# A change to a kernel

A Trainium2 kernel in raw Bass. Each change is traced through the code before it is run; then its result is given, and at the end why.

## The inputs

The reference program's inputs, by name, type and shape:

~~~text
r_feat_index: int32 [512, 39]
L0_rec_feat_value: float32 [512, 39]
L0_rec_emb_table: float32 [125000, 16]
L0_rec_linear_w: float32 [624, 1]
L0_rec_linear_b: float32 [1]
L0_rec_conv_w1: float32 [128, 39, 39]
L0_rec_conv_b1: float32 [128]
L0_rec_conv_w2: float32 [128, 64, 39]
L0_rec_conv_b2: float32 [128]
L0_rec_deep_w1: float32 [624, 400]
L0_rec_deep_b1: float32 [400]
L0_rec_bn_g1: float32 [400]
L0_rec_bn_b1: float32 [400]
L0_rec_deep_w2: float32 [400, 400]
L0_rec_deep_b2: float32 [400]
L0_rec_bn_g2: float32 [400]
L0_rec_bn_b2: float32 [400]
L0_rec_out_w: float32 [593, 1]
L0_rec_out_b: float32 [1]
~~~

## The kernel

This version passes the check below.

~~~python
import concourse.bass as bass
from concourse import mybir
from contextlib import ExitStack
BATCH, FIELDS, DIM, VOCAB = 512, 39, 16, 125000
H1, H2 = 128, 128
NEXT = H1 // 2
HIDDEN = 400
FLAT = FIELDS * DIM
BN_EPS = 1e-5
ROWS = 64
BLOCKS = BATCH // ROWS
TOK = DIM * ROWS
BANK = 512
CHUNKS = TOK // BANK
HALF_F = (FIELDS + 1) // 2
FLAT_FIELDS = [7, 7, 6]
FLAT_ROWS = [DIM * n for n in FLAT_FIELDS]
FLAT_TILES = [(q, half, DIM * min(n, FIELDS - HALF_F * half - 7 * q))
              for half in range(2) for q, n in enumerate(FLAT_FIELDS)]
OFFSETS = [[3 * t + 1, 3 * t + 2, 3 * t + 3] for t in range(6)] + [[19, FIELDS]]
L1_TILES = len(OFFSETS)
L2_PAIRS = FIELDS // 2
TAIL = L2_PAIRS
L2_ORDER = [TAIL] + list(range(L2_PAIRS))
L2_TILES = len(L2_ORDER)
PER_STEP = L1_TILES + L2_TILES
RING = 9
SPLIT_RING = 7
L1_SPLIT = [1, 3, 5]
L2_SPLIT = [TAIL, 0, 2, 4, 6, 8, 10, 12, 14, 16, 18]
POOL_LOW = {1: [1, 5], 2: [2, 6, 10, 14, 18]}
SPLITS_PER_STEP = len(L1_SPLIT) + len(L2_SPLIT)
assert PER_STEP % RING == 0 and SPLITS_PER_STEP % SPLIT_RING == 0
L1_SEQ = [(1, t) for t in range(L1_TILES)]
L2_SEQ = [(2, t) for t in L2_ORDER]
SEQ = L1_SEQ + L2_SEQ + L1_SEQ + (L1_SEQ + L2_SEQ) * (BLOCKS - 2) + L2_SEQ
HID_K = 100
HID_T = HIDDEN // HID_K
def is_split(tile):
    layer, t = tile
    return t in (L1_SPLIT if layer == 1 else L2_SPLIT)
def rows_of(tile):
    layer, t = tile
    return FIELDS * len(OFFSETS[t]) if layer == 1 else NEXT if t == TAIL else 128
def splits_before(s):
    return sum(is_split(x) for x in SEQ[:s])
def on_pool(tile):
    return tile[1] in POOL_LOW[tile[0]]
def loads_landed(s):
    return 16 * (s // RING + 1)
def first_of_l1(j):
    return [0, PER_STEP][j] if j < 2 else PER_STEP + L1_TILES + PER_STEP * (j - 2)
def first_of_l2(j):
    return L1_TILES if j == 0 else first_of_l1(j + 1) + (L1_TILES if j < BLOCKS - 1 else 0)
def build(nc, idx, emb, lin_w, lin_b, w1a, w1b, b1, w2, b2, dw1, db1, g1, be1, dw2, db2, g2, be2,
          ow_lin, ow_hi, ow_h2, ow_y, ob, out):
    F32, F32R, I32 = mybir.dt.float32, mybir.dt.float32r, mybir.dt.int32
    ALU, ACT, AX = mybir.AluOpType, mybir.ActivationFunctionType, mybir.AxisListType
    xs = nc.dram_tensor("xs_scratch", [BLOCKS * 2 * FIELDS, TOK], F32).ap()
    def xs_rows(row, groups, group_stride, n, row_stride):
        return bass.AP(xs.tensor, row * TOK, [[group_stride * TOK, groups], [row_stride * TOK, n], [1, TOK]])
    ctx = ExitStack()
    with ctx:
        def sb(name, shape, dt=F32):
            return ctx.enter_context(nc.sbuf_tensor(name, shape, dt))
        def ps(name, shape, dt=F32):
            return ctx.enter_context(nc.psum_tensor(name, shape, dt))
        def sem(name):
            return ctx.enter_context(nc.semaphore(name))
        idx_raw = sb("idx_raw", [128, BLOCKS, HALF_F], I32)
        idx_wrap = sb("idx_wrap", [128, BLOCKS, HALF_F], F32)
        idx_all = sb("idx_all", [128, BLOCKS, HALF_F], I32)
        idx_cur = sb("idx_cur", [128, HALF_F], I32)
        G = sb("G", [128, HALF_F * DIM])
        ident = sb("ident", [128, 128])
        flatT = sb("flatT", [FLAT_ROWS[0], len(FLAT_FIELDS), 2, BATCH])
        xT = sb("xT", [FLAT_ROWS[0], len(FLAT_FIELDS), 2, ROWS])
        ring = sb("ring", [128, RING, TOK])
        zh = sb("zh", [128, SPLIT_RING, TOK], F32R)
        zl = sb("zl", [128, SPLIT_RING, TOK], F32R)
        xa = sb("xa", [3 * FIELDS, TOK])
        hi = sb("hi", [128, TOK])
        h2s = sb("h2s", [128, TOK])
        hi_sum = sb("hi_sum", [128, BATCH])
        h2_sum = sb("h2_sum", [128, BATCH])
        w1s = sb("w1s", [3 * FIELDS, L1_TILES, H1])
        w1b_sb = sb("w1b_sb", [3 * FIELDS, L1_TILES, H1])
        w2s = sb("w2s", [128, L2_TILES, H2])
        w1h = sb("w1h", [3 * FIELDS, len(L1_SPLIT), H1], F32R)
        w1l = sb("w1l", [3 * FIELDS, len(L1_SPLIT), H1], F32R)
        w2h = sb("w2h", [128, len(L2_SPLIT), H2], F32R)
        w2l = sb("w2l", [128, len(L2_SPLIT), H2], F32R)
        b1_sb = sb("b1_sb", [H1, 1])
        b1_dup = sb("b1_dup", [128, 1])
        b2_sb = sb("b2_sb", [H2, 1])
        dw1_sb = sb("dw1_sb", [FLAT_ROWS[0], len(FLAT_TILES), HIDDEN])
        dw2_sb = sb("dw2_sb", [HID_K, HID_T, HIDDEN])
        vec = sb("vec", [HID_K, 6, HID_T])
        lw_sb = sb("lw_sb", [FLAT_ROWS[0], len(FLAT_TILES)])
        lb_sb = sb("lb_sb", [1, 1])
        pre = sb("pre", [HID_K, HID_T, BATCH])
        act = sb("act", [HID_K, HID_T, BATCH])
        stats = sb("stats", [HID_K, HID_T, 6])
        mv = sb("mv", [HID_K, HID_T, 2])
        bn = sb("bn", [HID_K, 8, HID_T])
        scale = sb("scale", [HID_K, 2, HID_T])
        shift = sb("shift", [HID_K, 2, HID_T])
        ow_lin_sb = sb("ow_lin_sb", [1, 1])
        ow_hi_sb = sb("ow_hi_sb", [128, 1])
        ow_h2_sb = sb("ow_h2_sb", [H2, 1])
        ow_y_sb = sb("ow_y_sb", [HID_K, HID_T])
        ob_sb = sb("ob_sb", [1, 1])
        lin = sb("lin", [1, BATCH])
        res = sb("res", [1, BATCH])
        p_h1 = ps("p_h1", [H1, TOK])
        p_h2 = ps("p_h2", [H2, TOK])
        p_n = ps("p_n", [128, TOK])
        p_t = ps("p_t", [128, BANK])
        p_e = ps("p_e", [128, BANK])
        p_d = [p_t, p_e]
        s_idx = sem("s_idx")
        s_clamp = sem("s_clamp")
        s_w = sem("s_w")
        s_small = sem("s_small")
        s_ident = sem("s_ident")
        s_cur = sem("s_cur")
        s_gather = sem("s_gather")
        s_sym = sem("s_sym")
        s_wh = sem("s_wh")
        s_wl = sem("s_wl")
        s_tp = sem("s_tp")
        s_te = sem("s_te")
        s_xs = sem("s_xs")
        s_load = [sem(f"s_load{r}") for r in range(RING)]
        s_xa = sem("s_xa")
        s_xa_free = sem("s_xa_free")
        s_z = sem("s_z")
        s_zh = sem("s_zh")
        s_free = [sem(f"s_free{r}") for r in range(RING)]
        s_parts = sem("s_parts")
        s_n = sem("s_n")
        s_n_free = sem("s_n_free")
        s_x = sem("s_x")
        s_l1 = sem("s_l1")
        s_l2 = sem("s_l2")
        s_hi = sem("s_hi")
        s_hi_sum = sem("s_hi_sum")
        s_h2 = sem("s_h2")
        s_h2_sum = sem("s_h2_sum")
        s_dp = sem("s_dp")
        s_pre = sem("s_pre")
        s_bn = sem("s_bn")
        s_eps = sem("s_eps")
        s_root = sem("s_root")
        s_coef = sem("s_coef")
        s_act = sem("s_act")
        s_lin_p = sem("s_lin_p")
        s_lin = sem("s_lin")
        s_acc = sem("s_acc")
        s_res = sem("s_res")
        s_out = sem("s_out")
        s_past = sem("s_past")
        def own_wait(eng, semaphore, value):
            eng.wait_ge(semaphore, value)
            eng.sem_inc(s_past, 1)
        block = ctx.enter_context(nc.Block())
        XS_WRITES = 2 * 4
        SMALL = 16 * (4 + 2 * len(FLAT_TILES) + 1 + 6 + 6)
        LAG = 6
        T_AT = 6
        T0_AT = 13
        GATHERS_AHEAD, GATHERS_L1 = 12, 18
        LOW_BEHIND = 2
        H1_SUM = 3
        H2_OUT, H2_SUM = 2, 6
        DEEP1_AT = (0, 3, 6, 9)
        DEEP2_AT = (7, 9, 11, 13)
        def steps(eng, step):
            with eng.Fori(0, BLOCKS - 4) as k:
                step(1, k)
            for j in range(BLOCKS - 3, BLOCKS):
                step(j, 0)
        @block.sync
        def _(sp):
            sp.dma_start(idx_raw[:, :, :], idx).then_inc(s_idx, 16)
            sp.dma_start(w1s[:, 0:6, :], w1a[:, 0:6, :]).then_inc(s_w, 16)
            sp.dma_start(w1s[0:78, 6, :], w1a[0:78, 6, :]).then_inc(s_w, 16)
            sp.dma_start(w1b_sb[:, 0:6, :], w1b[:, 0:6, :]).then_inc(s_w, 16)
            sp.dma_start(w1b_sb[0:39, 6, :], w1b[0:39, 6, :]).then_inc(s_w, 16)
            sp.dma_start(w2s[:, 0:L2_PAIRS, :], w2[0:128 * L2_PAIRS, :].rearrange("(t p) o -> p t o", p=128)).then_inc(s_w, 16)
            for half in range(2):
                sp.dma_start(w2s[NEXT * half:NEXT * (half + 1), TAIL, :], w2[128 * L2_PAIRS:, :]).then_inc(s_w, 16)
            sp.dma_start(b1_sb[:, :], b1).then_inc(s_small, 16)
            for half in range(2):
                sp.dma_start(b1_dup[NEXT * half:NEXT * (half + 1), :], b1[0:NEXT, :]).then_inc(s_small, 16)
            sp.dma_start(b2_sb[:, :], b2).then_inc(s_small, 16)
            row = 0
            for n, (_, _, r) in enumerate(FLAT_TILES):
                sp.dma_start(dw1_sb[0:r, n, :], dw1[row:row + r, :]).then_inc(s_small, 16)
                sp.dma_start(lw_sb[0:r, n:n + 1], lin_w[row:row + r, :]).then_inc(s_small, 16)
                row += r
            sp.dma_start(dw2_sb[:, :, :], dw2.rearrange("(t p) o -> p t o", p=HID_K)).then_inc(s_small, 16)
            for n, v in enumerate((db1, g1, be1, db2, g2, be2)):
                sp.dma_start(vec[:, n, :], v).then_inc(s_small, 16)
            for dst, src in ((lb_sb, lin_b), (ow_lin_sb, ow_lin), (ow_h2_sb, ow_h2),
                             (ow_y_sb, ow_y), (ob_sb, ob)):
                sp.dma_start(dst[:, :], src).then_inc(s_small, 16)
            sp.dma_start(ow_hi_sb[NEXT:128, :], ow_hi).then_inc(s_small, 16)
            def load_tiles(j, k, layer):
                row = (j + k) * 2 * FIELDS
                if layer == 1:
                    own_wait(sp, s_xs, 16 * XS_WRITES * (j + 1 + k))
                    own_wait(sp, s_xa_free, j + 1 + k)
                    sp.dma_start(xa[:, :], xs_rows(row, 3, 0, FIELDS, 1)).then_inc(s_xa, 16)
                seq0 = first_of_l1(j) if layer == 1 else first_of_l2(j)
                for n, (_, t) in enumerate(L1_SEQ if layer == 1 else L2_SEQ):
                    s = seq0 + n
                    slot = s % RING
                    if s >= RING:
                        own_wait(sp, s_free[slot], s // RING + PER_STEP // RING * k)
                    if layer == 1:
                        offs = OFFSETS[t]
                        rows = xs_rows(row + offs[0], len(offs), offs[1] - offs[0], FIELDS, 1)
                    else:
                        rows = xs_rows(row + 2 * t, 1 if t == TAIL else 2, 1, NEXT, 0)
                    sp.dma_start(ring[0:rows_of((layer, t)), slot, :], rows).then_inc(s_load[slot], 16)
            load_tiles(0, 0, 1)
            load_tiles(0, 0, 2)
            load_tiles(1, 0, 1)
            def step(j, k):
                if j + 1 < BLOCKS:
                    load_tiles(j + 1, k, 1)
                load_tiles(j, k, 2)
            steps(sp, step)
            sp.wait_ge(s_res, 1)
            sp.dma_start(out.rearrange("b o -> o b"), res[:, :]).then_inc(s_out, 16)
            sp.wait_ge(s_out, 16)
        @block.gpsimd
        def _(pool):
            def indices(j, k):
                if j:
                    own_wait(pool, s_tp, j + k)
                nc.gpsimd.tensor_copy(idx_cur[:, :], idx_all[:, bass.ds(j + k, 1), :].rearrange("p a f -> p (a f)")).then_inc(s_cur, 1)
                own_wait(pool, s_cur, j + 1 + k)
            def gather(fields):
                for f in fields:
                    nc.gpsimd.indirect_dma_start(
                        G[:, DIM * f:DIM * (f + 1)], None, emb[:, :],
                        bass.IndirectOffsetOnAxis(idx_cur[:, f:f + 1], 0)).then_inc(s_gather, 16)
            def low_part(s, k):
                q = splits_before(s)
                own_wait(pool, s_zh, q + 1 + SPLITS_PER_STEP * k)
                slot, part, r = s % RING, q % SPLIT_RING, rows_of(SEQ[s])
                nc.gpsimd.tensor_tensor(zl[0:r, part, :], ring[0:r, slot, :],
                                        zh[0:r, part, :].bitcast(F32), ALU.subtract).then_inc(s_free[slot], 1)
            def low_parts(j, k, layer, lows, fields=()):
                seq0 = first_of_l1(j) if layer == 1 else first_of_l2(j)
                for m, t in enumerate(lows):
                    low_part(seq0 + (L1_SEQ if layer == 1 else L2_SEQ).index((layer, t)), k)
                    gather(fields[len(fields) * m // len(lows):len(fields) * (m + 1) // len(lows)])
            low1, low2 = POOL_LOW[1], POOL_LOW[2]
            all_fields = list(range(HALF_F))
            ahead, then, rest = all_fields[:GATHERS_AHEAD], all_fields[GATHERS_AHEAD:GATHERS_L1], all_fields[GATHERS_L1:]
            pool.wait_ge(s_clamp, 3)
            indices(0, 0)
            gather(range(HALF_F))
            nc.gpsimd.memset(ident[:, :], 0.0).then_inc(s_ident, 1)
            pool.wait_ge(s_ident, 1)
            nc.gpsimd.affine_select(out=ident[:, :], in_=ident[:, :], compare_op=ALU.not_equal, fill=1.0,
                                    base=0, pattern=[[-1, 128]], channel_multiplier=1).then_inc(s_ident, 1)
            indices(1, 0)
            gather(all_fields[:12])
            low_parts(0, 0, 1, low1, all_fields[12:])
            indices(2, 0)
            low_parts(0, 0, 2, low2[:3], all_fields)
            low_parts(0, 0, 2, low2[3:4])
            indices(3, 0)
            low_parts(0, 0, 2, low2[4:], ahead[:4])
            low_parts(1, 0, 1, low1, ahead[4:])
            def step(j, k):
                early, late = j < BLOCKS - 2, j < BLOCKS - 3
                if j + 1 < BLOCKS:
                    low_parts(j + 1, k, 1, low1, then if early else [])
                low_parts(j, k, 2, low2[:1], rest if early else [])
                low_parts(j, k, 2, low2[1:2])
                if late:
                    indices(j + 3, k)
                    gather(ahead[:3])
                low_parts(j, k, 2, low2[2:], ahead[3:] if late else [])
            steps(pool, step)
        @block.vector
        def _(dve):
            nc.vector.sem_inc(s_xa_free, 1)
            dve.wait_ge(s_idx, 16)
            nc.vector.tensor_scalar(idx_wrap[:, :, :], idx_raw[:, :, :], 0.0, float(VOCAB), ALU.is_lt, ALU.mult).then_inc(s_clamp, 1)
            dve.wait_ge(s_clamp, 1)
            nc.vector.tensor_tensor(idx_wrap[:, :, :], idx_wrap[:, :, :], idx_raw[:, :, :], ALU.add).then_inc(s_clamp, 1)
            dve.wait_ge(s_clamp, 2)
            nc.vector.tensor_scalar(idx_all[:, :, :], idx_wrap[:, :, :], 0.0, float(VOCAB - 1), ALU.max, ALU.min).then_inc(s_clamp, 1)
            dve.wait_ge(s_w, 7 * 16)
            nc.vector.tensor_tensor(w1s[:, 0:6, :], w1s[:, 0:6, :], w1b_sb[:, 0:6, :], ALU.add).then_inc(s_sym, 1)
            nc.vector.tensor_tensor(w1s[0:39, 6, :], w1s[0:39, 6, :], w1b_sb[0:39, 6, :], ALU.add).then_inc(s_sym, 1)
            dve.wait_ge(s_wh, 1)
            dve.wait_ge(s_sym, 2)
            for n, t in enumerate(L1_SPLIT):
                nc.vector.tensor_tensor(w1l[:, n, :], w1s[:, t, :], w1h[:, n, :].bitcast(F32), ALU.subtract)
            for n, t in enumerate(L2_SPLIT):
                last = nc.vector.tensor_tensor(w2l[:, n, :], w2s[:, t, :], w2h[:, n, :].bitcast(F32), ALU.subtract)
            last.then_inc(s_wl, 1)
            def low_part(s, k):
                q = splits_before(s)
                dve.wait_ge(s_zh, q + 1 + SPLITS_PER_STEP * k)
                slot, part, r = s % RING, q % SPLIT_RING, rows_of(SEQ[s])
                if SEQ[s] == (2, TAIL):
                    nc.vector.tensor_tensor(zh[NEXT:128, part, :], ring[0:NEXT, slot, :],
                                            zh[0:NEXT, part, :].bitcast(F32), ALU.subtract).then_inc(s_free[slot], 1)
                else:
                    nc.vector.tensor_tensor(zl[0:r, part, :], ring[0:r, slot, :],
                                            zh[0:r, part, :].bitcast(F32), ALU.subtract).then_inc(s_free[slot], 1)
            def products(j, k, layer, extras=()):
                if layer == 1:
                    dve.wait_ge(s_xa, 16 * (j + 1) + 16 * k)
                else:
                    dve.wait_ge(s_n, j + 1 + k)
                seq0 = first_of_l1(j) if layer == 1 else first_of_l2(j)
                tiles = L1_SEQ if layer == 1 else L2_SEQ
                for n, tile in enumerate(tiles):
                    s = seq0 + n
                    slot, r = s % RING, rows_of(tile)
                    dve.wait_ge(s_load[slot], loads_landed(s) + 16 * PER_STEP // RING * k)
                    by = (xa if layer == 1 else p_n)[0:r, :]
                    nc.vector.tensor_tensor(ring[0:r, slot, :], by, ring[0:r, slot, :], ALU.mult).then_inc(s_z, 1)
                    if n >= LOW_BEHIND and is_split(tiles[n - LOW_BEHIND]) and not on_pool(tiles[n - LOW_BEHIND]):
                        low_part(s - LOW_BEHIND, k)
                    for work in [w for at, w in extras if at == n]:
                        work()
                dve.wait_ge(s_z, seq0 + len(tiles) + PER_STEP * k)
                nc.vector.sem_inc(s_xa_free if layer == 1 else s_n_free, 1)
            def sum_d(dst, src, j, k):
                return nc.vector.tensor_reduce(dst[:, bass.ds(ROWS * j + ROWS * k, ROWS)],
                                               src.rearrange("p (d b) -> p b d", d=DIM), AX.X, ALU.add)
            def sum_h2(j, k):
                dve.wait_ge(s_h2, j + 1 + k)
                sum_d(h2_sum[:, :], h2s[:, :], j, k).then_inc(s_h2_sum, 1)
            def sum_hi(j, k):
                dve.wait_ge(s_hi, j + 1 + k)
                sum_d(hi_sum[NEXT:128, :], hi[NEXT:128, :], j, k).then_inc(s_hi_sum, 1)
            count = [0]
            def chain(ins):
                count[0] += 1
                ins.then_inc(s_bn, 1)
                dve.wait_ge(s_bn, count[0])
            def statistics(layer, t):
                dve.wait_ge(s_pre, layer * HID_T + t + 1)
                chain(nc.vector.bn_stats(stats[:, t, :], pre[:, t, :]))
                chain(nc.vector.bn_aggr(mv[:, t, :], stats[:, t, :]))
            def add_eps(layer):
                nc.vector.tensor_scalar(bn[:, 0, :], mv[:, :, 1], BN_EPS, None, ALU.add).then_inc(s_eps, 1)
            def coefficients(layer):
                dve.wait_ge(s_root, layer + 1)
                chain(nc.vector.reciprocal(bn[:, 2, :], bn[:, 1, :]))
                chain(nc.vector.tensor_tensor(bn[:, 3, :], bn[:, 0, :], bn[:, 2, :], ALU.mult))
                chain(nc.vector.tensor_tensor(bn[:, 4, :], bn[:, 3, :], bn[:, 1, :], ALU.add))
                chain(nc.vector.tensor_scalar(bn[:, 5, :], bn[:, 4, :], 0.5, None, ALU.mult))
                chain(nc.vector.reciprocal(bn[:, 6, :], bn[:, 5, :]))
                chain(nc.vector.tensor_tensor(scale[:, layer, :], bn[:, 6, :], vec[:, 3 * layer + 1, :], ALU.mult))
                chain(nc.vector.tensor_tensor(bn[:, 7, :], mv[:, :, 0], scale[:, layer, :], ALU.mult))
                nc.vector.tensor_tensor(shift[:, layer, :], vec[:, 3 * layer + 2, :], bn[:, 7, :], ALU.subtract).then_inc(s_coef, 1)
            products(0, 0, 1)
            products(0, 0, 2, [(H1_SUM, lambda: sum_hi(0, 0))])
            products(1, 0, 1)
            def step(j, k):
                if j + 1 < BLOCKS:
                    products(j + 1, k, 1)
                extras = [(H2_SUM, lambda: sum_h2(j - 1, k)), (H1_SUM, lambda: sum_hi(j, k))]
                if j == BLOCKS - 2:
                    extras += [(n + LAG + 1, lambda t=t: statistics(0, t)) for t, n in enumerate(DEEP1_AT)]
                    extras += [(17, lambda: add_eps(0))]
                    extras += [(18, lambda: (dve.wait_ge(s_small, SMALL), coefficients(0)))]
                if j == BLOCKS - 1:
                    extras += [(n + LAG, lambda t=t: statistics(1, t)) for t, n in enumerate(DEEP2_AT[:-1])]
                products(j, k, 2, extras)
            steps(dve, step)
            statistics(1, HID_T - 1)
            add_eps(1)
            coefficients(1)
            sum_h2(BLOCKS - 1, 0)
        @block.tensor
        def _(pe):
            def transposes(j, k):
                own_wait(pe, s_gather, 16 * HALF_F * (j + 1 + k))
                if j:
                    own_wait(pe, s_te, j + k)
                for q, r in enumerate(FLAT_ROWS):
                    last = nc.tensor.transpose(p_t[0:r, 128 * q:128 * (q + 1)],
                                               G[:, FLAT_ROWS[0] * q:FLAT_ROWS[0] * q + r], ident[:, :])
                last.then_inc(s_tp, 1)
            def contract(j, k, layer, extras=()):
                acc = p_h1 if layer == 1 else p_h2
                seq0 = first_of_l1(j) if layer == 1 else first_of_l2(j)
                tiles = L1_SEQ if layer == 1 else L2_SEQ
                if j:
                    pe.wait_ge(s_hi if layer == 1 else s_h2, j + k)
                for n, tile in enumerate(tiles):
                    s = seq0 + n
                    t, slot, r = tile[1], s % RING, rows_of(tile)
                    first, final = n == 0, n == len(tiles) - 1
                    def mm(c, w, x, start=False, stop=False):
                        return nc.tensor.matmul(acc[:, BANK * c:BANK * (c + 1)], w, x[:, BANK * c:BANK * (c + 1)],
                                                start=start, stop=stop)
                    if not is_split(tile):
                        pe.wait_ge(s_z, s + 1 + PER_STEP * k)
                        w = (w1s if layer == 1 else w2s)[0:r, t, :]
                        for c in range(CHUNKS):
                            last = mm(c, w, ring[0:r, slot, :], first, final)
                    else:
                        q = splits_before(s)
                        part = q % SPLIT_RING
                        i = (L1_SPLIT if layer == 1 else L2_SPLIT).index(t)
                        wh, wl = ((w1h, w1l) if layer == 1 else (w2h, w2l))
                        wh, wl = wh[0:r, i, :], wl[0:r, i, :]
                        high, low = zh[0:r, part, :], zl[0:r, part, :]
                        if layer == 2 and t == TAIL:
                            wh, wl, high = w2h[:, i, :], w2l[:, i, :], zh[:, part, :]
                            pe.wait_ge(s_free[slot], s // RING + 1 + PER_STEP // RING * k)
                            for c in range(CHUNKS):
                                mm(c, wl, high, first)
                            for c in range(CHUNKS):
                                last = mm(c, wh, high, False, final)
                        else:
                            pe.wait_ge(s_zh, q + 1 + SPLITS_PER_STEP * k)
                            for c in range(CHUNKS):
                                mm(c, wl, high, first)
                            for c in range(CHUNKS):
                                mm(c, wh, high)
                            pe.wait_ge(s_free[slot], s // RING + 1 + PER_STEP // RING * k)
                            for c in range(CHUNKS):
                                last = mm(c, wh, low, False, final)
                    last.then_inc(s_parts if is_split(tile) else s_free[slot], 1)
                    for work in [w for at, w in extras if at == n]:
                        work()
                if is_split(tile):
                    own_wait(pe, s_parts, splits_before(s) + 1 + SPLITS_PER_STEP * k)
                else:
                    own_wait(pe, s_free[slot], s // RING + 1 + PER_STEP // RING * k)
                nc.tensor.sem_inc(s_l1 if layer == 1 else s_l2, 1)
            def deep(layer, t):
                n = layer * HID_T + t
                if n >= 2:
                    pe.wait_ge(s_pre, n - 1)
                if layer == 0:
                    if t == 0:
                        pe.wait_ge(s_te, BLOCKS)
                        pe.wait_ge(s_small, SMALL)
                    parts = [(dw1_sb[0:r, c, :], flatT[0:r, q, half, :]) for c, (q, half, r) in enumerate(FLAT_TILES)]
                else:
                    if t == 0:
                        pe.wait_ge(s_act, HID_T)
                    parts = [(dw2_sb[:, c, :], act[:, c, :]) for c in range(HID_T)]
                for c, (w, x) in enumerate(parts):
                    last = nc.tensor.matmul(p_d[n % 2][0:HID_K, :], w[:, HID_K * t:HID_K * (t + 1)], x,
                                            start=c == 0, stop=c == len(parts) - 1)
                last.then_inc(s_dp, 1)
            def linear():
                pe.wait_ge(s_pre, HID_T)
                for c, (q, half, r) in enumerate(FLAT_TILES):
                    last = nc.tensor.matmul(p_e[0:1, :], lw_sb[0:r, c:c + 1], flatT[0:r, q, half, :],
                                            start=c == 0, stop=c == len(FLAT_TILES) - 1)
                last.then_inc(s_lin_p, 1)
            pe.wait_ge(s_ident, 2)
            transposes(0, 0)
            pe.wait_ge(s_wl, 1)
            contract(0, 0, 1)
            transposes(1, 0)
            contract(0, 0, 2, [(T0_AT, lambda: transposes(2, 0))])
            contract(1, 0, 1)
            def step(j, k):
                if j + 1 < BLOCKS:
                    contract(j + 1, k, 1)
                extras = []
                if j < BLOCKS - 2:
                    extras += [(T_AT, lambda: transposes(j + 2, k))]
                if j == BLOCKS - 2:
                    extras += [(n, lambda t=t: deep(0, t)) for t, n in enumerate(DEEP1_AT)]
                if j == BLOCKS - 1:
                    extras += [(1, linear)]
                    extras += [(n, lambda t=t: deep(1, t)) for t, n in enumerate(DEEP2_AT)]
                contract(j, k, 2, extras)
            steps(pe, step)
            total = p_h1[0:1, 0:BANK]
            pe.wait_ge(s_lin, 1)
            nc.tensor.matmul(total, ow_lin_sb[:, :], lin[:, :], start=True, stop=False)
            pe.wait_ge(s_hi_sum, BLOCKS)
            nc.tensor.matmul(total, ow_hi_sb[NEXT:128, :], hi_sum[NEXT:128, :], start=False, stop=False)
            pe.wait_ge(s_act, 2 * HID_T)
            for t in range(HID_T):
                nc.tensor.matmul(total, ow_y_sb[:, t:t + 1], act[:, t, :], start=False, stop=False)
            pe.wait_ge(s_h2_sum, BLOCKS)
            nc.tensor.matmul(total, ow_h2_sb[:, :], h2_sum[:, :], start=False, stop=True).then_inc(s_acc, 1)
        @block.scalar
        def _(sc):
            sc.wait_ge(s_sym, 2)
            for n, t in enumerate(L1_SPLIT):
                nc.scalar.activation(w1h[:, n, :], w1s[:, t, :], ACT.Copy)
            for n, t in enumerate(L2_SPLIT):
                last = nc.scalar.activation(w2h[:, n, :], w2s[:, t, :], ACT.Copy)
            last.then_inc(s_wh, 1)
            def out_of_transposes(j, k):
                sc.wait_ge(s_tp, j + 1 + k)
                if j:
                    sc.wait_ge(s_xs, 16 * XS_WRITES * j + 16 * XS_WRITES * k)
                for q, r in enumerate(FLAT_ROWS):
                    nc.scalar.activation(xT[0:r, q, :, :].rearrange("p a b -> p (a b)"), p_t[0:r, 128 * q:128 * (q + 1)],
                                         ACT.Copy).then_inc(s_x, 1)
                for q, r in enumerate(FLAT_ROWS):
                    last = nc.scalar.activation(flatT[0:r, q, :, bass.ds(ROWS * j + ROWS * k, ROWS)],
                                                p_t[0:r, 128 * q:128 * (q + 1)].rearrange("p (a b) -> p a b", a=2), ACT.Copy)
                last.then_inc(s_te, 1)
                sc.wait_ge(s_x, len(FLAT_ROWS) * (j + 1) + len(FLAT_ROWS) * k)
                for copy in range(2):
                    for q, half, fields in [(0, 0, 7), (1, 0, 7), (2, 0, 6), (2, 1, 5)]:
                        halves = 2 if q < 2 else 1
                        row = (j + k) * 2 * FIELDS + FIELDS * copy + 7 * q + HALF_F * half
                        dst = bass.AP(xs.tensor, row * TOK, [[ROWS, DIM * fields], [HALF_F * TOK, halves], [1, ROWS]])
                        sc.dma_start(dst, xT[0:DIM * fields, q, half:half + halves, :]).then_inc(s_xs, 16)
            def high_parts(j, k, layer, extras=()):
                seq0 = first_of_l1(j) if layer == 1 else first_of_l2(j)
                for n, tile in enumerate(L1_SEQ if layer == 1 else L2_SEQ):
                    s = seq0 + n
                    if is_split(tile):
                        q = splits_before(s)
                        sc.wait_ge(s_z, s + 1 + PER_STEP * k)
                        if q >= SPLIT_RING:
                            sc.wait_ge(s_parts, q - SPLIT_RING + 1 + SPLITS_PER_STEP * k)
                        r = rows_of(tile)
                        nc.scalar.activation(zh[0:r, q % SPLIT_RING, :], ring[0:r, s % RING, :], ACT.Copy).then_inc(s_zh, 1)
                    for work in [w for at, w in extras if at == n]:
                        work()
            def out_of_l1(j, k):
                sc.wait_ge(s_l1, j + 1 + k)
                if j:
                    sc.wait_ge(s_n_free, j + k)
                for half in range(2):
                    last = nc.scalar.activation(p_n[NEXT * half:NEXT * (half + 1), :], p_h1[0:NEXT, :], ACT.Relu,
                                                bias=b1_dup[NEXT * half:NEXT * (half + 1), :])
                last.then_inc(s_n, 1)
                if j:
                    sc.wait_ge(s_hi_sum, j + k)
                nc.scalar.activation(hi[NEXT:128, :], p_h1[NEXT:128, :], ACT.Relu, bias=b1_sb[NEXT:128, :]).then_inc(s_hi, 1)
            def out_of_l2(j, k):
                sc.wait_ge(s_l2, j + 1 + k)
                if j:
                    sc.wait_ge(s_h2_sum, j + k)
                nc.scalar.activation(h2s[:, :], p_h2[:, :], ACT.Relu, bias=b2_sb[:, :]).then_inc(s_h2, 1)
            def deep_bias(layer, t):
                n = layer * HID_T + t
                sc.wait_ge(s_dp, n + 1)
                if layer:
                    sc.wait_ge(s_act, HID_T)
                nc.scalar.activation(pre[:, t, :], p_d[n % 2][0:HID_K, :], ACT.Identity, bias=vec[:, 3 * layer, t:t + 1]).then_inc(s_pre, 1)
            def deep_root(layer):
                sc.wait_ge(s_eps, layer + 1)
                nc.scalar.activation(bn[:, 1, :], bn[:, 0, :], ACT.Sqrt).then_inc(s_root, 1)
            def deep_act(layer):
                sc.wait_ge(s_coef, layer + 1)
                if layer:
                    sc.wait_ge(s_dp, 2 * HID_T)
                for t in range(HID_T):
                    nc.scalar.activation(act[:, t, :], pre[:, t, :], ACT.Relu, bias=shift[:, layer, t:t + 1],
                                         scale=scale[:, layer, t:t + 1]).then_inc(s_act, 1)
            def linear():
                sc.wait_ge(s_lin_p, 1)
                nc.scalar.activation(lin[:, :], p_e[0:1, :], ACT.Identity, bias=lb_sb[:, :]).then_inc(s_lin, 1)
            out_of_transposes(0, 0)
            high_parts(0, 0, 1)
            sc.wait_ge(s_small, SMALL)
            out_of_l1(0, 0)
            out_of_transposes(1, 0)
            high_parts(0, 0, 2, [(T0_AT + LAG, lambda: out_of_transposes(2, 0))])
            high_parts(1, 0, 1)
            def step(j, k):
                out_of_l1(j, k)
                extras = []
                if j + 1 < BLOCKS:
                    high_parts(j + 1, k, 1)
                extras += [(H2_OUT, lambda: out_of_l2(j - 1, k))]
                if j < BLOCKS - 2:
                    extras += [(T_AT + LAG, lambda: out_of_transposes(j + 2, k))]
                if j == BLOCKS - 2:
                    extras += [(n + LAG, lambda t=t: deep_bias(0, t)) for t, n in enumerate(DEEP1_AT)]
                    extras += [(17, lambda: deep_root(0))]
                    extras += [(18, lambda: deep_act(0))]
                if j == BLOCKS - 1:
                    extras += [(8, linear)]
                    extras += [(n + LAG, lambda t=t: deep_bias(1, t)) for t, n in enumerate(DEEP2_AT)]
                high_parts(j, k, 2, extras)
                if j == BLOCKS - 1:
                    deep_root(1)
                    deep_act(1)
                    out_of_l2(j, 0)
            steps(sc, step)
            sc.wait_ge(s_acc, 1)
            nc.scalar.activation(res[:, :], p_h1[0:1, 0:BANK], ACT.Identity, bias=ob_sb[:, :]).then_inc(s_res, 1)
def kernel(**inputs):
    import numpy as _np
    import concourse.bacc as _bacc
    from concourse import mybir as _mybir
    from concourse.bass_utils import run_bass_kernel_spmd as _run
    a = {k.replace("L0_rec_", ""): _np.asarray(v) for k, v in inputs.items()}
    w1 = a["conv_w1"]
    i = _np.arange(FIELDS)
    order = [k for tile in OFFSETS for k in tile]
    fwd = _np.concatenate([w1[:, i, (i + k) % FIELDS].T for k in order] + [w1[:, i, i].T])
    bwd = _np.concatenate([w1[:, (i + k) % FIELDS, i].T for k in order] + [w1[:, i, i].T])
    fields = _np.minimum(_np.arange(2 * HALF_F), FIELDS - 1).reshape(2, HALF_F)
    idx = a["r_feat_index"].reshape(BLOCKS, ROWS, FIELDS)[:, :, fields].transpose(2, 1, 0, 3).reshape(128, BLOCKS, HALF_F)
    def tiles(w):
        return w.reshape(L1_TILES, 3 * FIELDS, H1).transpose(1, 0, 2)
    def hidden(v):
        return v.reshape(HID_T, HID_K).T
    ow = a["out_w"]
    cuts = [0, 1, 1 + NEXT, 1 + NEXT + H2, 1 + NEXT + H2 + HIDDEN]
    ow_lin, ow_hi, ow_h2, ow_y = (ow[cuts[n]:cuts[n + 1]] for n in range(4))
    sent = {
        "idx": idx, "emb": a["emb_table"],
        "lin_w": a["linear_w"], "lin_b": a["linear_b"].reshape(1, 1),
        "w1a": tiles(fwd), "w1b": tiles(bwd), "b1": a["conv_b1"].reshape(H1, 1),
        "w2": a["conv_w2"].transpose(2, 1, 0).reshape(FIELDS * NEXT, H2), "b2": a["conv_b2"].reshape(H2, 1),
        "dw1": a["deep_w1"], "db1": hidden(a["deep_b1"]), "g1": hidden(a["bn_g1"]), "be1": hidden(a["bn_b1"]),
        "dw2": a["deep_w2"], "db2": hidden(a["deep_b2"]), "g2": hidden(a["bn_g2"]), "be2": hidden(a["bn_b2"]),
        "ow_lin": ow_lin, "ow_hi": ow_hi, "ow_h2": ow_h2, "ow_y": hidden(ow_y), "ob": a["out_b"].reshape(1, 1),
    }
    nc = _bacc.Bacc("TRN2", target_bir_lowering=False, num_devices=1)
    arrays, args = {}, []
    for name, v in sent.items():
        v = _np.ascontiguousarray(v)
        arrays[f"in_{name}"] = v
        args.append(nc.dram_tensor(f"in_{name}", v.shape, _mybir.dt.from_np(v.dtype), kind="ExternalInput").ap())
    out = nc.dram_tensor("out_y", (BATCH, 1), _mybir.dt.float32, kind="ExternalOutput").ap()
    build(nc, *args, out)
    r = _run(nc, [arrays], core_ids=[0])
    return r.results[0]["out_y"]
~~~

## The check

Each version is built for the chip and then run in the instruction-level simulator with its race detector on. The run must end, and the outputs must be finite and agree with the reference within bounds. A version can fail by a data race, a semaphore race, a deadlock, NaN or inf, wrong values, a read of memory that it has not written, or a refusal by the build. The simulator fills memory that was never written with NaN and refuses most reads of bytes that still belong to an earlier tile.

## Change 1, to the kernel above

~~~diff
--- before.py
+++ after.py
@@ -17,7 +17,7 @@
 FLAT_ROWS = [DIM * n for n in FLAT_FIELDS]
 FLAT_TILES = [(q, half, DIM * min(n, FIELDS - HALF_F * half - 7 * q))
               for half in range(2) for q, n in enumerate(FLAT_FIELDS)]
-OFFSETS = [[3 * t + 1, 3 * t + 2, 3 * t + 3] for t in range(6)] + [[19, FIELDS]]
+OFFSETS = [[3 * t + 1, 3 * t + 2, 3 * t + 3] for t in range(6)] + [[0, 19]]
 L1_TILES = len(OFFSETS)
 L2_PAIRS = FIELDS // 2
 TAIL = L2_PAIRS
@@ -125,6 +125,7 @@
         s_ident = sem("s_ident")
         s_cur = sem("s_cur")
         s_gather = sem("s_gather")
+        s_zero = sem("s_zero")
         s_sym = sem("s_sym")
         s_wh = sem("s_wh")
         s_wl = sem("s_wl")
@@ -164,7 +165,9 @@
             eng.wait_ge(semaphore, value)
             eng.sem_inc(s_past, 1)
         block = ctx.enter_context(nc.Block())
-        XS_WRITES = 2 * 4
+        XS_PARTS = [[(0, None, 7), (1, None, 7), (2, 0, 6), (2, 1, 5)], [(0, 0, 7), (1, 0, 7), (2, 0, 5)]]
+        XS_WRITES = sum(map(len, XS_PARTS))
+        XS_AT = 17
         SMALL = 16 * (4 + 2 * len(FLAT_TILES) + 1 + 6 + 6)
         LAG = 6
         T_AT = 6
@@ -186,7 +189,7 @@
             sp.dma_start(w1s[:, 0:6, :], w1a[:, 0:6, :]).then_inc(s_w, 16)
             sp.dma_start(w1s[0:78, 6, :], w1a[0:78, 6, :]).then_inc(s_w, 16)
             sp.dma_start(w1b_sb[:, 0:6, :], w1b[:, 0:6, :]).then_inc(s_w, 16)
-            sp.dma_start(w1b_sb[0:39, 6, :], w1b[0:39, 6, :]).then_inc(s_w, 16)
+            sp.dma_start(w1b_sb[FIELDS:2 * FIELDS, 6, :], w1b[FIELDS:2 * FIELDS, 6, :]).then_inc(s_w, 16)
             sp.dma_start(w2s[:, 0:L2_PAIRS, :], w2[0:128 * L2_PAIRS, :].rearrange("(t p) o -> p t o", p=128)).then_inc(s_w, 16)
             for half in range(2):
                 sp.dma_start(w2s[NEXT * half:NEXT * (half + 1), TAIL, :], w2[128 * L2_PAIRS:, :]).then_inc(s_w, 16)
@@ -206,7 +209,16 @@
                              (ow_y_sb, ow_y), (ob_sb, ob)):
                 sp.dma_start(dst[:, :], src).then_inc(s_small, 16)
             sp.dma_start(ow_hi_sb[NEXT:128, :], ow_hi).then_inc(s_small, 16)
-            def load_tiles(j, k, layer):
+            def write_scratch(j, k):
+                own_wait(sp, s_x, len(FLAT_ROWS) * (j + 1) + len(FLAT_ROWS) * k)
+                for copy in range(2):
+                    for q, half, fields in XS_PARTS[copy]:
+                        halves = 2 if half is None else 1
+                        half = half or 0
+                        row = (j + k) * 2 * FIELDS + FIELDS * copy + 7 * q + HALF_F * half
+                        dst = bass.AP(xs.tensor, row * TOK, [[ROWS, DIM * fields], [HALF_F * TOK, halves], [1, ROWS]])
+                        sp.dma_start(dst, xT[0:DIM * fields, q, half:half + halves, :]).then_inc(s_xs, 16)
+            def load_tiles(j, k, layer, scratch_at=None, scratch_j=None):
                 row = (j + k) * 2 * FIELDS
                 if layer == 1:
                     own_wait(sp, s_xs, 16 * XS_WRITES * (j + 1 + k))
@@ -224,13 +236,17 @@
                     else:
                         rows = xs_rows(row + 2 * t, 1 if t == TAIL else 2, 1, NEXT, 0)
                     sp.dma_start(ring[0:rows_of((layer, t)), slot, :], rows).then_inc(s_load[slot], 16)
+                    if n == scratch_at and scratch_j is not None:
+                        write_scratch(scratch_j, k)
+            write_scratch(0, 0)
             load_tiles(0, 0, 1)
-            load_tiles(0, 0, 2)
+            write_scratch(1, 0)
+            load_tiles(0, 0, 2, XS_AT, 2)
             load_tiles(1, 0, 1)
             def step(j, k):
                 if j + 1 < BLOCKS:
                     load_tiles(j + 1, k, 1)
-                load_tiles(j, k, 2)
+                load_tiles(j, k, 2, XS_AT, j + 2 if j < BLOCKS - 2 else None)
             steps(sp, step)
             sp.wait_ge(s_res, 1)
             sp.dma_start(out.rearrange("b o -> o b"), res[:, :]).then_inc(s_out, 16)
@@ -297,9 +313,11 @@
             nc.vector.tensor_tensor(idx_wrap[:, :, :], idx_wrap[:, :, :], idx_raw[:, :, :], ALU.add).then_inc(s_clamp, 1)
             dve.wait_ge(s_clamp, 2)
             nc.vector.tensor_scalar(idx_all[:, :, :], idx_wrap[:, :, :], 0.0, float(VOCAB - 1), ALU.max, ALU.min).then_inc(s_clamp, 1)
+            nc.vector.memset(w1b_sb[0:FIELDS, 6, :], 0.0).then_inc(s_zero, 1)
+            dve.wait_ge(s_zero, 1)
             dve.wait_ge(s_w, 7 * 16)
             nc.vector.tensor_tensor(w1s[:, 0:6, :], w1s[:, 0:6, :], w1b_sb[:, 0:6, :], ALU.add).then_inc(s_sym, 1)
-            nc.vector.tensor_tensor(w1s[0:39, 6, :], w1s[0:39, 6, :], w1b_sb[0:39, 6, :], ALU.add).then_inc(s_sym, 1)
+            nc.vector.tensor_tensor(w1s[0:78, 6, :], w1s[0:78, 6, :], w1b_sb[0:78, 6, :], ALU.add).then_inc(s_sym, 1)
             dve.wait_ge(s_wh, 1)
             dve.wait_ge(s_sym, 2)
             for n, t in enumerate(L1_SPLIT):
@@ -516,13 +534,6 @@
                     last = nc.scalar.activation(flatT[0:r, q, :, bass.ds(ROWS * j + ROWS * k, ROWS)],
                                                 p_t[0:r, 128 * q:128 * (q + 1)].rearrange("p (a b) -> p a b", a=2), ACT.Copy)
                 last.then_inc(s_te, 1)
-                sc.wait_ge(s_x, len(FLAT_ROWS) * (j + 1) + len(FLAT_ROWS) * k)
-                for copy in range(2):
-                    for q, half, fields in [(0, 0, 7), (1, 0, 7), (2, 0, 6), (2, 1, 5)]:
-                        halves = 2 if q < 2 else 1
-                        row = (j + k) * 2 * FIELDS + FIELDS * copy + 7 * q + HALF_F * half
-                        dst = bass.AP(xs.tensor, row * TOK, [[ROWS, DIM * fields], [HALF_F * TOK, halves], [1, ROWS]])
-                        sc.dma_start(dst, xT[0:DIM * fields, q, half:half + halves, :]).then_inc(s_xs, 16)
             def high_parts(j, k, layer, extras=()):
                 seq0 = first_of_l1(j) if layer == 1 else first_of_l2(j)
                 for n, tile in enumerate(L1_SEQ if layer == 1 else L2_SEQ):
~~~

### Trace

1. The hunks, in order.
 - `OFFSETS`: last tile `[19, FIELDS]` becomes `[0, 19]`.
 - New semaphore `s_zero`.
 - `XS_WRITES = 8` becomes the count of `XS_PARTS`; `XS_AT = 17` is new.
 - The DMA into `w1b_sb` tile 6 moves from partitions 0:39 to 39:78.
 - `write_scratch` is added on `sp`; it waits on `s_x`, reads `xT`, writes `xs` and increments `s_xs`.
 - `load_tiles` gains `scratch_at` and `scratch_j`, with calls in the prologue and `step`.
 - `dve` gains a memset of `w1b_sb[0:39, 6, :]`, and the tile 6 add widens to 0:78.
 - The scratch DMAs and their `s_x` wait leave `sc`.

2. Weights of tile 6. On the host `order` ends `0, 19`, then the diagonal padding. Rows 0:39 of `fwd` hold the k=0 diagonal and rows 39:78 hold k=19. Is the diagonal doubled? The memset writes zeros to `w1b_sb[0:39, 6, :]`, and the DMA writes `bwd` for k=19 into 39:78. The add over 0:78 gives diagonal + 0 and fwd + bwd. The old tile had k=39, which is the diagonal too, with no bwd part. The sum over offsets is the same, in another row order. Values hold.

3. Order of those writes. The memset touches partitions 0:39 and the DMA touches 39:78, so they share no bytes. The add follows `dve.wait_ge(s_zero, 1)` and `dve.wait_ge(s_w, 7 * 16)`. There are still seven `s_w` DMAs: four for w1a/w1b, one for w2 and two for the tail halves. The memset and the add both start at partition 0. The Trainium skill's VectorE page says its pipeline flush does not make a same-engine read after write safe; the `s_zero` wait supplies that order.

4. Rows of `xs`. Are all rows that are read still written? The largest layer 1 row is 19+38 = 57; tile 5 reaches 18+38 = 56. `xa` reads 0..38, and layer 2 reads 0..38. Copy 0 writes fields 0..6 and 20..26, 7..13 and 27..33, 14..19, and 34..38. Copy 1 writes rows 39..45, 46..52 and 53..57, which are fields 0..18. Row 57 is field 18, and (19+38) mod 39 = 18. Rows 58..77 are neither written nor read. No gap.

5. Shapes and counts. `half is None` gives `halves = 2` and `half = 0`, so `xT[0:112, q, 0:2, :]` meets a destination of [112, 2, 64]. The part (2, 0, 5) gives `xT[0:80, 2, 0:1, :]` against [80, 1, 64]. `XS_WRITES` = 4+3 = 7, so a block adds 112 to `s_xs`. Both waiters use the same constant.

6. Reuse of `xT`. `sc` waits for `s_xs` ≥ 112 before the block 1 copies, 224 before block 2. The block 1 DMAs can be issued only after `s_x` ≥ 6, hence after `sc` passed 112, so no later increment can fill the earlier count. On `sp` the DMA reads `xT` after three completed increments per block. No race and no ambiguous wait appears here.

7. The first trips on `sp`. `write_scratch(0, 0)` waits for `s_x` ≥ 3. All weight and small DMAs were issued before it, so `sc` can pass `s_sym` and reach `out_of_transposes(0, 0)`; `s_gather` reaches 320 through `pool`, and `s_tp` reaches 1. The wait is met. `load_tiles(0, 0, 1)` issues s=0..6. `write_scratch(1, 0)` waits for `s_x` ≥ 6. That comes after `out_of_l1(0, 0)`, which needs `s_l1` = 1 and thus only loads 0..6. Pool's second gather needs `s_tp` ≥ 1 and the block 0 layer 1 low parts, also covered. It passes.

8. The third write. `load_tiles(0, 0, 2, XS_AT, 2)` starts at `first_of_l2(0)` = 7. Loads n=0..17 are s=7..24. After n=17, `write_scratch(2, 0)` waits for `s_x` ≥ 3·3 = 9, and only afterwards are n=18 and 19 (s=25, 26) issued. Where does `s_x` go from 6 to 9? In the prologue it is `high_parts(0, 0, 2, [(T0_AT + LAG, lambda: out_of_transposes(2, 0))])`, with T0_AT + LAG = 13 + 6 = 19.

9. What does `sc` do before that extra at n=19? `L2_ORDER` is [19, 0, 1, ..., 18], so n=19 is t=18. It is in `L2_SPLIT`, so the body runs before the extras: `sc.wait_ge(s_z, s + 1 + PER_STEP * k)` with s=26 and k=0, which is `s_z` ≥ 27. `dve` raises `s_z` to 27 only with the product of s=26, after waiting on `s_load[8]` ≥ `loads_landed(26)` = 16·(26//9+1) = 48. Slot 8 receives s=8, 17 and 26, so 32 is the most without load 26. Even the product of s=25 lacks its load.

10. Could anything else supply the count? `s_x` is incremented only in `out_of_transposes`, and three calls are needed for 9. `sc` is in program order, and the call for block 2 stands after the wait for 27. `s_load[8]` is incremented only by `sp`. The cycle is `sp` on `s_x` ≥ 9, `sc` on `s_z` ≥ 27, `dve` on `s_load[8]` or earlier on `s_load[7]`, and back to `sp`. `dve` in fact stops at s=25, slot 7, needing 48 with 32 present. In the kernel before the change `sp` had no `s_x` wait, so no such edge existed.

11. The steady loop, briefly. In `step` the extra is at T_AT + LAG = 12. n=12 is t=11, and the last split before it is n=11. Loads up to n=17 are issued before `sp` waits there, so that loop would not close the cycle. Only the prologue does.

12. Ranking. Weights, rows, counts and buffer order all close. The cycle of steps 8 to 10 does not depend on timing and is met in block 0's layer 2. No race was found ahead of it. The forecast is a deadlock, with `sp`, `sc` and `dve` waiting on each other for ever.

Verdict before the run: it deadlocks (chance of passing: 2 in 100).

### Result

The version deadlocked.

~~~text
DeadlockException: Deadlock detected!
simulate(): machine quiescent with 32 timeline(s) still parked — deadlock:
  core 0 I-1011: parked on SemWait { wait: SyncWait { sync_type: semaphore, id: 126, ant_name: Some("s_zh"), wait_mode: sem_ge_imm, wait_value: Some(14), wait_reg: None }, receive_overhead_ns: 8 }
  core 0 I-1354: parked on SemWait { wait: SyncWait { sync_type: semaphore, id: 121, ant_name: Some("s_load7"), wait_mode: sem_ge_imm, wait_value: Some(48), wait_reg: None }, receive_overhead_ns: 7 }
  core 0 I-170: parked on SemWait { wait: SyncWait { sync_type: semaphore, id: 139, ant_name: Some("s_x"), wait_mode: sem_ge_imm, wait_value: Some(9), wait_reg: None }, receive_overhead_ns: 0 }
  core 0 I-1970: parked on SemWait { wait: SyncWait { sync_type: semaphore, id: 133, ant_name: Some("s_free6"), wait_mode: sem_ge_imm, wait_value: Some(3), wait_reg: None }, receive_overhead_ns: 29 }
[cut]
~~~

## Trying a fix

Steps 8 to 10 found it. I-170 is `write_scratch(2, 0)` awaiting `s_x` 9, and I-1354 is s=25 awaiting `s_load7` 48. The message is cut; `sc` likely awaits `s_z` 27. The prologue write must follow load 26; the `step` call's `XS_AT` may stay.

~~~diff
--- before.py
+++ after.py
@@ -242,5 +242,5 @@
             load_tiles(0, 0, 1)
             write_scratch(1, 0)
-            load_tiles(0, 0, 2, XS_AT, 2)
+            load_tiles(0, 0, 2, L2_TILES - 1, 2)
             load_tiles(1, 0, 1)
             def step(j, k):
~~~

With n=19, loads 25 and 26 are issued before `sp` waits, so `s_z` can reach 27 and `sc` can raise `s_x` to 9. `load_tiles(1, 0, 1)` then waits for `s_xs` 224 with block 2's writes already issued; these are ordered after `sc` passed 224, so they cannot race with that count. The loop's wait follows n=17, while its extra needs only n=11. The remaining risk is a fault later in the run that the deadlock hid. Chance of passing: 91 in 100.

The patched version passed the check.

The run confirms that the place of the prologue's scratch write was the fault and that `XS_AT` in `step` may stay; the patched version was not run on a chip. The patch cures the cycle and undoes no part of the change; block 2's write now follows loads 25 and 26 on `sp`. The try's `s_z` 27 is a reading of a left-out line. An earlier extra on `sc`, at n=18, is another place, untested.

## Why change 1 failed

Each engine's block runs its waits in program order, so a wait on `sp` must not stand ahead of a load that the awaited engine needs before it signals. The rule comes from the code. Before the change the scratch DMAs were issued on `sc`, after the copies into `xT` and `flatT`, so no load stood behind them. A chip would hang too (not run), because the cycle depends on no timing.

The trace in hindsight. The verdict was right, and steps 8 to 10 decided it. The patched version keeps `XS_AT` inside `step`, and its pass agrees with step 11, where the extra on `sc` stands at n=12, ahead of the wait on `sp` after n=17.

To carry over. When a DMA and its wait move to the queue that also feeds a ring, compare their place in that queue with the tile index the producing engine must pass before it signals. Do so separately for the prologue and the loop, whose offsets may differ, here 19 and 12.
